# A change to a kernel

A Trainium2 kernel in Tile. Each change is traced through the code before it is run; then its result is given, and at the end why.

## The inputs

From the reference program:

~~~python
kernel_name = 'mk_adaln_ffn_d2_seqx_r8_230b3b'
~~~

The reference program's inputs, by name, type and shape:

~~~text
x: float32 [8, 256, 128]
itok_B_0_2: int32 [8]
itok_B_0_8: int32 [8]
L0_cond_W1: float32 [128, 32]
L0_cond_b1: float32 [32]
L0_cond_v: float32 [32]
L0_ffn_gate_weight: float32 [8, 128]
L0_ffn_w1: float32 [8, 512, 128]
L0_ffn_b1: float32 [8, 512]
L0_ffn_w2: float32 [8, 128, 512]
L0_ffn_b2: float32 [8, 128]
L1_cond_W1: float32 [10, 128, 32]
L1_cond_b1: float32 [10, 32]
L1_cond_W2: float32 [10, 32, 128]
L1_cond_b2: float32 [10, 128]
L1_cond_gamma: float32 [10, 128]
L1_cond_beta: float32 [10, 128]
L1_ffn_gate_w: float32 [128, 8]
L1_ffn_w1: float32 [8, 128, 512]
L1_ffn_b1: float32 [8, 512]
L1_ffn_w2: float32 [8, 512, 128]
L1_ffn_b2: float32 [8, 128]
L1_ffn_gamma: float32 [128]
L1_ffn_beta: float32 [128]
~~~

## The kernel

This version passes the check below. Parts that the changes do not touch are left out, as marked.

~~~python
import itertools
from collections import deque
from contextlib import ExitStack
import concourse.bass as bass
import concourse.tile as tile
from concourse import mybir
from concourse.masks import make_identity
from concourse._compat import with_exitstack
F32 = mybir.dt.float32
I32 = mybir.dt.int32
BF16 = mybir.dt.bfloat16
AF = mybir.ActivationFunctionType
ALU = mybir.AluOpType
AX = mybir.AxisListType
SYNC = mybir.DependencyInfo(mybir.DependencyClass.Sync, mybir.DependencyReason.DATA)
SP, PE, DVE = mybir.EngineType.SP, mybir.EngineType.PE, mybir.EngineType.DVE
ACT, POOL = mybir.EngineType.Activation, mybir.EngineType.Pool
PSUM = bass.MemoryType.PSUM
DRAM = bass.MemoryType.DRAM
B, S, D = 8, 256, 128
P = 128
NT = B * S // P
NG = 4
GT = NT // NG
GN = GT * P
UNITS = [(0, 0, 4), (1, 0, 4), (2, 0, 4), (3, 0, 2), (3, 2, 2)]
NU = len(UNITS)
SLOTS = {2: 17, 3: 21, 4: 39}
E, HC = 8, 4
A = 32
LANE = 64
NL = 10
KTH = 4 * 128 * 6 - 1
NEG = -1.0e30
LN_EPS = 1.0e-5
NSCR = 15
RCAP = NT * P
ROWS = E * RCAP
ROW_BITS = 15
RW = D + 2
NSLOT = SLOTS[NU - 1]
SURE = 36
EARLY = 6
FIRST = 4
CLASSES = 3
SETTLED = max(SLOTS[NU - 2] + E, 4 * EARLY + E - 1)
SETTLED_FIRST = max(SLOTS[NU - 2] + E, 4 * FIRST + E - 1)
PLACED = SURE - 4
LATE = B - EARLY
assert PLACED >= SETTLED and LATE * 2 == GT
NOWHERE = 1 << 20
SEARCH = 16
SEARCH_GAP = 3
CHAIN_GAP = 5
GATES_GAP = 16
DRAIN = 4
LEAD = 5
FORWARD = 3
PRIMED = 3
AHEAD = 2
TOGETHER = 4
C_W1 = 0
C_G0 = C_W1 + A
C_G1 = C_G0 + E
C_B10 = C_G1 + E
C_B20 = C_B10 + E * HC
C_B11 = C_B20 + E
C_B21 = C_B11 + E * HC
C_LG = C_B21 + E
C_LB = C_LG + 1
NCOL = C_LB + 1
XW = D + E + 1
def halves(u):
    g, o, nt = UNITS[u]
    b = (g * GT + o) // 2
    return (b, b + 1) if nt == GT else (b, b)
@with_exitstack
def tile_adaln_ffn_d2(ctx: ExitStack, tc: tile.TileContext, x, ptype, lang, cols, b1v,
                      w10, w20, w11d, w21d, lw1, lw2, lgb, out):
    nc = tc.nc
    xv = x.rearrange("(g b) (p u) d -> g b p u d", b=2, u=2)
    const = ctx.enter_context(tc.tile_pool(name="const", bufs=1))
    first = ctx.enter_context(tc.tile_pool(name="first", bufs=E))
    keep = ctx.enter_context(tc.tile_pool(name="keep", bufs=NG))
    work = ctx.enter_context(tc.tile_pool(name="work", bufs=2))
    small = ctx.enter_context(tc.tile_pool(name="small", bufs=4))
    dram = ctx.enter_context(tc.tile_pool(name="dram", bufs=1, space=DRAM))
    psb = ctx.enter_context(tc.tile_pool(name="psb", bufs=4, space=PSUM))
    psy = ctx.enter_context(tc.tile_pool(name="psy", bufs=2, space=PSUM))
    pss = ctx.enter_context(tc.tile_pool(name="pss", bufs=2, space=PSUM))
    xg, xp = [], []
    for g in range(NG):
        xg.append(keep.tile([P, GT, XW], F32, tag="xg", name=f"xg{g}"))
        xp.append(work.tile([P, 2, S], F32, tag="scr", name=f"xp{g}", bufs=NSCR))
    ptb = const.tile([P, B], I32, name="ptb")
    lgi = const.tile([P, B], I32, name="lgi")
    col = const.tile([P, NCOL], F32, name="col")
    bva = const.tile([A, 2], F32, name="bva")
    ident = const.tile([P, P], F32, name="ident")
    beginning = ExitStack()
    beginning.enter_context(tc.manual_schedule(engines={PE, DVE, ACT, POOL}))
    ones = const.tile([P, P], F32, name="ones")
    nc.vector.memset(ones, 1.0)
    make_identity(nc, ident)
    used = const.tile([P, E], F32, name="used")
    nc.vector.memset(used, 0.0)
    nc.gpsimd.dma_start(out=col, in_=cols)
    nc.gpsimd.dma_start(out=ptb, in_=ptype.partition_broadcast(P))
    for g in range(NG - 1):
        for i, queue in enumerate((nc.sync, nc.scalar)):
            queue.dma_start(out=xp[g][:, i, :], in_=xv[g, i].rearrange("p u d -> p (u d)"))
    nc.sync.dma_start(out=bva, in_=b1v)
    nc.scalar.dma_start(out=xp[NG - 1], in_=xv[NG - 1].rearrange("b p u d -> p b (u d)"))
    nc.sync.dma_start(out=lgi, in_=lang.partition_broadcast(P))
    for g in range(NG):
        for i in range(2):
            nc.sync.dma_start(out=xg[g][:, 2 * i:2 * i + 2, :D], in_=xv[g, i])
    w10s, w20s = [], []
    for e in range(E):
        t = first.tile([P, HC * P], F32, tag="w1", name=f"w10_{e}")
        nc.sync.dma_start(out=t, in_=w10[e])
        w10s.append(t)
        t = first.tile([P, HC, D], F32, tag="w2", name=f"w20_{e}")
        nc.sync.dma_start(out=t, in_=w20[e])
        w20s.append(t)
    for g in range(NG):
        nc.gpsimd.memset(xg[g][:, :, XW - 1:], 1.0)
    of_tile = const.tile([P, 2, 2], F32, name="of_tile")
    nc.gpsimd.memset(of_tile, 1.0)
    for sign, last in ((1, 0), (-1, A - 1)):
        nc.gpsimd.affine_select(out=of_tile, in_=of_tile, pattern=[[-sign * A, 2], [-2 * sign * A, 2]],
                                compare_op=ALU.is_ge, fill=0.0, base=last, channel_multiplier=sign)
    hide = work.tile([P, HC, GN], F32, tag="hT", name="hide")[:, :3, :]
    nc.vector.memset(hide, 0.0)
    for i, (sign, keeps) in enumerate(((-1, ALU.is_ge), (1, ALU.is_ge), (1, ALU.not_equal))):
        nc.gpsimd.affine_select(out=hide[:, i, :], in_=hide[:, i, :],
                                pattern=[[sign, 2], [-sign, 2], [-2 * sign, P]], compare_op=keeps, fill=NEG,
                                base=0, channel_multiplier=2 * sign)
    at_home = const.tile([P, B], F32, name="at_home")
# ... lines 140 to 142 left out
    jrow = const.tile([P, 2], F32, name="jrow")
    nc.gpsimd.iota(jrow, pattern=[[1, 2]], base=0, channel_multiplier=2,
                   allow_small_or_imprecise_dtypes=True)
    ptf = const.tile([P, B], F32, name="ptf")
    nc.gpsimd.tensor_copy(ptf, ptb)
    e0 = const.tile([P, B], F32, name="e0")
    nc.gpsimd.tensor_scalar(e0, ptf, 0.0, None, ALU.is_equal)
    e1 = const.tile([P, B], F32, name="e1")
    nc.gpsimd.tensor_scalar(e1, ptf, 1.0, None, ALU.is_equal)
    kind = const.tile([P, B], I32, name="kind")
# ... lines 153 to 158 left out
    for u, (g, o, nt) in enumerate(UNITS):
        la = const.tile([LANE + A + 1, D + 1], F32, name=f"lw2_{u}")
        las.append(la)
        for i, b in enumerate(halves(u)):
            if nt == GT or not i:
                t = const.tile([P, A], F32, name=f"lw1_{b}")
                nc.sync.dma_start(out=t, in_=lw1[bass.ds(langs[b] * P, P), :])
                lws.append(t)
            nc.sync.dma_start(out=la[i * LANE:i * LANE + A + 1, :], in_=lw2[bass.ds(langs[b] * (A + 1), A + 1), :])
            if nt == GT or not i:
                t = const.tile([P, 2 * D], F32, name=f"lgb_{b}")
                nc.sync.dma_start(out=t, in_=lgb[bass.ds(langs[b], 1), :].rearrange("o w -> (o w)").partition_broadcast(P))
                lgs.append(t)
    logit = const.tile([P, E, NT], F32, name="logit")
    xT, poolT, resid, gd0 = {}, {}, {}, {}
    done = set()
    def scratch(name):
        return work.tile([P, 2, S], F32, tag="scr", name=name, bufs=NSCR)
    front = work.tile([P, HC, GN], F32, tag="hT", name="front").rearrange("p c n -> p (c n)")
# ... lines 178 to 180 left out
    idle = pss.tile([P, GN], F32, tag="sm", name="idle")
    def pass_time(n, weights, rhs):
        for _ in range(n):
            nc.tensor.matmul(idle[:, :rhs.shape[1]], lhsT=weights, rhs=rhs, start=True, stop=True)
    pass_time(6, ones, ones)
    vw = small.tile([P, 2, A], F32, tag="sl", name="vw", bufs=1)
    nc.vector.memset(vw, 0.0)
    bv = const.tile([P, 2], F32, name="bv")
    def turned_tokens(g):
        tp = psb.tile([P, GT, P], F32, tag="big", name=f"xTp{g}")
        for t in range(GT):
            nc.tensor.transpose(tp[:, t, :], xp[g][:, t // 2, t % 2 * P:(t % 2 + 1) * P], ident)
        xT[g] = keep.tile([P, GN], F32, tag="xT", name=f"xT{g}")
        (nc.scalar.copy if g < NG - 1 else nc.vector.tensor_copy)(xT[g], tp.rearrange("p t d -> p (t d)"))
    units, inner, gps = {}, {}, {}
    def products(g):
        units[g] = psb.tile([P, P], F32, tag="big", name=f"units{g}")
        for t in range(GT):
            nc.tensor.matmul(units[g][t * A:(t + 1) * A, :], lhsT=col[:, C_W1:C_W1 + A],
                             rhs=xT[g][:, t * P:(t + 1) * P], start=True, stop=True)
    def bent(g):
        inner[g] = const.tile([P, P], F32, name=f"inner{g}")
        nc.scalar.activation(inner[g], units[g], AF.Tanh, bias=bv[:, 0:1])
    gates_at, gates_of = {}, {}
    def gate_logits(g):
        gates_at[g] = psb.tile([P, P], F32, tag="big", name=f"g0p{g}")
        for t in range(GT):
            nc.tensor.matmul(gates_at[g][t * A:(t + 1) * A, :], lhsT=col[:, C_G0:C_G0 + A],
                             rhs=xT[g][:, t * P:(t + 1) * P], start=True, stop=True)
    def gates_down(g):
        gates_of[g] = work.tile([P, P], F32, tag="gT", name=f"g0s{g}")
        nc.scalar.copy(gates_of[g], gates_at[g])
    def gates_turned(g, space):
        gates_at[g] = space[0].tile([P, GT, A], F32, tag=space[1], name=f"g0t{g}")
        nc.tensor.transpose(gates_at[g].rearrange("p t c -> p (t c)"), gates_of[g], ident)
    def taken(g):
        nc.scalar.copy(xg[g][:, :, D:D + E], gates_at[g][:, :, :E])
    sp = pss.tile([P, S], F32, tag="sm", name="scp")
    def scores(groups):
        for u in range(2):
            for g in groups:
                nc.tensor.matmul(sp[g * A:(g + 1) * A, :].rearrange("b (p u) -> b p u", u=2)[:, :, u],
                                 lhsT=vw[:, u, :], rhs=inner[g], start=True, stop=True)
# ... lines 224 to 227 left out
    bvp = psy.tile([P, 2], F32, tag="y", name="bvp")
# ... lines 229 to 245 left out
    out8 = const.tile([P, 3], F32, name="out8")
    for i, flag in enumerate((e0, e1)):
        own = small.tile([P, B], F32, tag="own", name=f"own{i}", bufs=2)
# ... lines 249 to 252 left out
    cnt = const.tile([P, 2, B], F32, name="cnt")
    def places(jt):
        c1 = small.tile([P, 2], F32, tag="c1", name=f"c1_{jt}")
        nc.vector.tensor_scalar(c1[:, 0:1], jrow[:, jt:jt + 1], float(2 - S), None, ALU.add)
        nc.vector.tensor_scalar(c1[:, 1:2], jrow[:, jt:jt + 1], -1.0, 1.0, ALU.mult, ALU.add)
        nc.vector.tensor_scalar(cnt[:, jt, :], e0, c1[:, 0:1], float(S - 1), ALU.mult, ALU.add)
        nc.vector.scalar_tensor_tensor(cnt[:, jt, :], e1, c1[:, 1:2], cnt[:, jt, :], ALU.mult, ALU.add)
    def table(b):
        return nc.values_load(kind[0:1, b:b + 1], engines=(DVE,), min_val=0, max_val=2,
                              skip_runtime_bounds_check_because="2 - 2 e0 - e1, of flags")
    tables = {0: table(0)}
    places(0)
    slp = psy.tile([P, NG, 2, 2], F32, tag="y", name="slp")
# ... lines 266 to 268 left out
    sl = const.tile([P, NG, 2, 2], F32, name="sl")
# ... lines 270 to 284 left out
    tops = [psb.tile([P, S], F32, tag="big", name="top0"), pss.tile([P, S], F32, tag="sm", name="top1")]
    idle = pss.tile([P, GN], F32, tag="sm", name="idle2")
    for g in range(1, NG):
        pair = psb.tile([P, 2, S], F32, tag="big", name=f"tops{g}")
# ... lines 289 to 298 left out
    def probs(b):
        g, i = b // 2, b % 2
        m = scratch(f"probs{b}")
        at = tables.pop(b) if b in tables else table(b)
        nc.vector.tensor_tensor(m, hide[:, bass.ds(at, 1), :].rearrange("p k (t j) -> p (k t) j", t=2),
                                tops[b].unsqueeze(1).to_broadcast([P, 2, S]), ALU.subtract)
        for lt in range(2):
            nc.scalar.activation(m[:, lt, :], m[:, lt, :], AF.Exp, bias=sl[:, g, lt, i:i + 1])
        masks[b] = m
    pooled = {}
    def pool(b, space):
        m, g, i = masks[b], b // 2, b % 2
        pp = space[0].tile([P, 2, XW], F32, tag=space[1], name=f"poolp{b}")
        for jt in range(2):
            for lt in range(2):
                nc.tensor.matmul(pp[:, jt, :], lhsT=m[:, lt, jt * P:(jt + 1) * P], rhs=xg[g][:, 2 * i + lt, :],
                                 start=(lt == 0), stop=(lt == 1))
        pooled[b] = pp
    def scaled(b):
        pp = pooled[b]
        rs = small.tile([P, 2], F32, tag="rs", name=f"rs{b}")
        nc.vector.tensor_tensor(rs, pp[:, :, XW - 1], cnt[:, :, b], ALU.mult)
        nc.vector.reciprocal(rs, rs)
        pooled[b] = scratch(f"pooled{b}")[:, :, :D]
        nc.vector.tensor_tensor(pooled[b], pp[:, :, :D], rs.unsqueeze(2).to_broadcast([P, 2, D]), ALU.mult)
        nc.vector.tensor_tensor(logit.rearrange("p e t -> p t e")[:, 2 * b:2 * b + 2, :], pp[:, :, D:D + E],
                                rs.unsqueeze(2).to_broadcast([P, 2, E]), ALU.mult)
    def turned(g, space):
        tp = space[0].tile([P, GT, P], F32, tag=space[1], name=f"poolTp{g}")
        for t in range(GT):
            nc.tensor.transpose(tp[:, t, :], pooled[2 * g + t // 2][:, t % 2, :], ident)
        poolT[g] = keep.tile([P, GN], F32, tag="poolT", name=f"poolT{g}")
        nc.vector.tensor_copy(poolT[g], tp.rearrange("p t d -> p (t d)"))
        done.add(("pool", g))
# ... lines 333 to 336 left out
    BIG, Y, SM = (psb, "big"), (psy, "y"), (pss, "sm")
# ... lines 338 to 349 left out
    def poolings():
        pool(7, SM)
        for b in (2, 3, 7):
            scaled(b)
        yield
        yield
        for g in range(1, NG):
            turned(g, SM)
            yield
            yield
    nhalf = const.tile([P, GT], F32, name="nhalf")
    begin = nc.gpsimd.memset(nhalf, -0.5)
    tc.add_manual_dep(begin.ins, apart.ins.name, SYNC, reason="leaves the vector engine its port until then")
    rank = const.tile([P, E], F32, name="rank")
    nc.gpsimd.iota(rank, pattern=[[-1, E]], base=E, channel_multiplier=0,
                   allow_small_or_imprecise_dtypes=True)
    tri = const.tile([P, P], BF16, name="tri")
# ... lines 367 to 369 left out
    one16 = const.tile([P, P], BF16, name="one16")
    nc.gpsimd.memset(one16, 1.0)
    eoff = const.tile([P, E], F32, name="eoff")
    nc.gpsimd.iota(eoff, pattern=[[RCAP, E]], base=0, channel_multiplier=0,
                   allow_small_or_imprecise_dtypes=True)
    dest = const.tile([P, 2, NT], I32, name="dest")
    nc.gpsimd.iota(dest.rearrange("p s (n t) -> p s n t", t=2), pattern=[[1, 2], [4 * P, B], [2, 2]], base=0,
                   channel_multiplier=4)
    full = const.tile([P, NT], F32, name="full")
    nc.gpsimd.iota(full, pattern=[[P, NT]], base=P, channel_multiplier=0,
                   allow_small_or_imprecise_dtypes=True)
    begun = const.tile([P, NT], F32, name="begun")
    nc.gpsimd.iota(begun, pattern=[[P, NT]], base=1, channel_multiplier=0,
                   allow_small_or_imprecise_dtypes=True)
    upto = const.tile([P, E, E], F32, name="upto")
# ... lines 385 to 387 left out
    kth = const.tile([P, NSLOT], F32, name="kth")
    nc.gpsimd.iota(kth, pattern=[[1, NSLOT]], base=0, channel_multiplier=0,
                   allow_small_or_imprecise_dtypes=True)
    empty = work.tile([P, GT, RW], F32, tag="zr", name="empty", bufs=4)
    nc.gpsimd.memset(empty, 0.0)
    steps = const.tile([P, SEARCH + 1, 3], I32, name="steps")
# ... lines 394 to 403 left out
    nowhere = const.tile([P, GT], F32, name="nowhere")
    nc.gpsimd.memset(nowhere, float(NOWHERE))
    has = [const.tile([LANE + A + 1, S], F32, name=f"ha{i}") for i in range(2)]
# ... lines 407 to 410 left out
    b2p = pss.tile([E, P], F32, tag="sm", name="b2p")
    nc.tensor.transpose(b2p, col[:, C_B21:C_B21 + E], ident)
    b2r = const.tile([E, P], F32, name="b2r")
    nc.vector.tensor_copy(b2r, b2p)
    def rows_to_dram(src, n, name):
        tp = pss.tile([P, P], F32, tag="sm", name=f"gTp_{name}")
        nc.tensor.transpose(tp[:n, :], src, ident)
        ts = work.tile([P, P], F32, tag="gT", name=f"gT_{name}")
        nc.vector.tensor_copy(ts[:n, :], tp[:n, :])
        d = dram.tile([n, P], F32, name=f"gd_{name}")
        nc.gpsimd.dma_start(out=d, in_=ts[:n, :])
        return d
    def threshold():
        lflat = logit.rearrange("p e t -> p (e t)")
        def below(values, name):
            n = values.shape[1]
            c = small.tile([P, 3], BF16, tag="kc", name=f"kc_{name}")
            for i in range(n):
                flags = small.tile([P, P], BF16, tag="flags", name=f"fl_{name}_{i}", bufs=2)
                with nc.allow_low_precision("counts up to 128, which bf16 holds exactly"):
                    nc.vector.tensor_scalar(flags, lflat, values[:, i:i + 1], None, ALU.is_lt, ALU.add,
                                            accum_out=c[:, i:i + 1])
            tot = pss.tile([P, 3], F32, tag="sm", name=f"kt_{name}")
            nc.tensor.matmul(tot[:, :n], lhsT=one16, rhs=c[:, :n], start=True, stop=True)
            return tot[:, :n]
        tot = below(steps.bitcast(F32)[:, SEARCH, 0:1], "s")
        found = small.tile([P, 1], I32, tag="found", name="found_s")
        nc.vector.tensor_scalar(found, tot, float(KTH), -1.0, ALU.is_gt, ALU.mult)
        for k, low in enumerate((*range(29, 0, -2), 0)):
            n = 3 if low else 1
            trial = small.tile([P, 3], I32, tag="tr", name=f"tr_{low}")[:, :n]
# ... lines 442 to 445 left out
            ok = small.tile([P, 3], F32, tag="ok", name=f"ok_{low}")[:, :n]
            up = small.tile([P, 1], F32, tag="up", name=f"up_{low}")
            nc.vector.tensor_scalar(ok, tot, float(KTH), None, ALU.is_le, ALU.add, accum_out=up)
            bits = small.tile([P, 1], I32, tag="bits", name=f"bits_{low}")
            nc.vector.tensor_scalar(bits, up, float(1 << low), None, ALU.mult)
            after = small.tile([P, 1], I32, tag="found", name=f"found_{low}")
            nc.vector.tensor_tensor(after, found, bits, ALU.bitwise_xor)
            found = after
        gate = const.tile([P, P], F32, name="gate")
# ... lines 455 to 458 left out
    def tokens_first(src, nt, name):
        tp = pss.tile([P, GT, P], F32, tag="sm", name=name)
        for t in range(nt):
            nc.tensor.transpose(tp[:, t, :], src[:, t * P:(t + 1) * P], ident)
        return tp[:, :nt, :]
    def normed(src, dst, name, wait=0):
        nt = src.shape[1]
        mv = small.tile([P, GT, 2], F32, tag="mv", name=f"mv_{name}")
        for t in range(nt):
            st = small.tile([P, 6], F32, tag="st", name=f"st_{name}_{t}")
# ... lines 469 to 472 left out
        ve = small.tile([P, GT], F32, tag="ve", name=f"ve_{name}")[:, :nt]
        nc.vector.tensor_scalar(ve, mv[:, :nt, 1], LN_EPS, None, ALU.add)
        rstd = small.tile([P, GT], F32, tag="rstd", name=f"rstd_{name}")[:, :nt]
        nc.gpsimd.tensor_tensor(rstd, ve, nhalf[:, :nt], ALU.pow)
        yield
        for _ in range(wait):
# ... lines 479 to 486 left out
    def over_experts(v):
        return v.unsqueeze(2).to_broadcast([P, v.shape[1], E])
    def top_one(v, name):
        nt = v.shape[1]
        mx = small.tile([P, GT], F32, tag="mx", name=f"mx_{name}")[:, :nt]
        nc.vector.tensor_reduce(mx, v, AX.X, ALU.max)
        s = small.tile([P, GT, E], F32, tag="s", name=f"s_{name}")[:, :nt, :]
        nc.vector.tensor_tensor(s, v, over_experts(mx), ALU.is_equal)
        nc.vector.tensor_tensor(s, s, rank.unsqueeze(1).to_broadcast([P, nt, E]), ALU.mult)
        ms = small.tile([P, GT], F32, tag="ms", name=f"ms_{name}")[:, :nt]
        nc.vector.tensor_reduce(ms, s, AX.X, ALU.max)
        oh = small.tile([P, GT, E], F32, tag="oh", name=f"oh_{name}")[:, :nt, :]
        nc.vector.tensor_tensor(oh, s, over_experts(ms), ALU.is_equal)
        return oh, mx
    xs = dram.tile([ROWS + GT * P, RW], F32, name="xs")
    ys = dram.tile([2 * NT * P, D], F32, name="ys")
    last, lists, scatters, tiles = [None], {}, [], []
    holding = const.tile([P, CLASSES - 1, E], F32, name="holding")
    b2d = dram.tile([E, P], F32, name="b2d")
    b2all = const.tile([P, E, D], F32, name="b2all")
    w21 = const.tile([P, E, HC * D], F32, name="w21")
    nc.gpsimd.tensor_copy(empty.bitcast(I32)[:, :, D], nowhere)
    nc.sync.dma_start(out=b2d, in_=b2r)
    for e in range(E):
        nc.sync.dma_start(out=w21[:, e, :], in_=w21d[e].rearrange("p c d -> p (c d)"))
    nc.sync.dma_start(out=b2all.rearrange("p e d -> p (e d)"),
                      in_=b2d.rearrange("e d -> (e d)").partition_broadcast(P))
    for n in range(EARLY, B):
        nc.sync.dma_start(out=ys[n * 4 * P:(n + 1) * 4 * P, :].rearrange("(p t) d -> p t d", t=GT), in_=empty[:, :, :D])
    rows = xs.rearrange("(p m t) c -> p m (t c)", p=P, t=GT)
    nc.sync.dma_start(out=rows, in_=empty.rearrange("p t c -> p (t c)").unsqueeze(1).to_broadcast(list(rows.shape)))
    def cumulated(f, name):
        shape = [P, CLASSES, E, E]
        c3 = small.tile(shape, F32, tag="c3", name=f"c3_{name}", bufs=1)
        nc.vector.tensor_tensor(c3, upto.unsqueeze(1).to_broadcast(shape), f.unsqueeze(2).to_broadcast(shape), ALU.mult)
        cf = small.tile([P, CLASSES, E], F32, tag="cf", name=f"cf_{name}", bufs=2)
        nc.vector.tensor_reduce(cf, c3, AX.X, ALU.add)
        for i in range(1, CLASSES):
            nc.vector.tensor_scalar(cf[:, i, :], cf[:, i, :], cf[:, i - 1, E - 1:], None, ALU.add)
        return cf
    def tiles_of(counts, edges, name, f=None):
        c2 = small.tile([P, E, NT], F32, tag="c2", name=f"c2_{name}", bufs=1)
        nc.vector.tensor_tensor(c2, counts.unsqueeze(2).to_broadcast([P, E, NT]),
                                edges.unsqueeze(1).to_broadcast([P, E, NT]), ALU.is_ge)
        if f is None:
            f = small.tile([P, E], F32, tag="f", name=f"nf_{name}", bufs=2)
        nc.vector.tensor_reduce(f, c2, AX.X, ALU.add)
        return f
    def listed(f, cf, first, k0, k1, name, skip=0):
        n, ne, counted = k1 - k0, CLASSES * E, kth[:, skip:skip + k1 - k0]
        shape = [P, n, ne]
        past = small.tile(shape, F32, tag="past", name=f"past_{name}", bufs=1)
        nc.vector.tensor_tensor(past, counted.unsqueeze(2).to_broadcast(shape),
                                cf.rearrange("p i e -> p (i e)").unsqueeze(1).to_broadcast(shape), ALU.is_ge)
        ek = small.tile([P, n], F32, tag="ek", name=f"ek_{name}", bufs=1)
# ... lines 542 to 544 left out
        step = small.tile([P, ne], F32, tag="step", name=f"step_{name}", bufs=1)
# ... lines 546 to 550 left out
        row = small.tile([P, n], F32, tag="row", name=f"row_{name}", bufs=1)
# ... lines 552 to 558 left out
        rows = const.tile([P, 2, n], I32, name=f"rows_{name}")
# ... lines 560 to 562 left out
    def adapt(u, acc):
        g, o, nt = UNITS[u]
        n, t0 = nt * P, g * GT + o
        batches = range(t0 // 2, (t0 + nt) // 2)
        x2T = work.tile([P, GN], F32, tag="x2T", name=f"x2T{u}")[:, :n]
        nc.vector.tensor_tensor(x2T, acc, xT[g][:, o * P:o * P + n], ALU.add)
        yield
        fp = tokens_first(acc, nt, f"fp{u}")
        x2 = work.tile([P, GT, D], F32, tag="x2", name=f"x2_{u}")[:, :nt, :]
# ... lines 572 to 574 left out
        hp = psb.tile([LANE + A, S], F32, tag="big", name=f"adp{u}")[:, :m]
# ... lines 576 to 582 left out
        dps = [psb.tile([P, 2, D], F32, tag="big", name=f"dp{u}_{i}") for i in range(2)]
# ... lines 584 to 588 left out
        z = work.tile([P, GT, D], F32, tag="xr", name=f"xr{u}")[:, :nt, :]
        for i in range(2):
            part = slice(i * nt // 2, (i + 1) * nt // 2)
            nc.vector.tensor_tensor(z[:, part, :], dps[i][:, :nt // 2, :], x2[:, part, :], ALU.add)
        yield
        last_unit = u == NU - 1
        yield from normed(z, z, f"l{u}", int(last_unit))
        if not last_unit:
            yield
        for i, b in enumerate(batches):
            zb = z[:, 2 * i:2 * i + 2, :]
            nc.vector.tensor_tensor(zb, zb, lgs[b][:, :D].unsqueeze(1).to_broadcast([P, 2, D]), ALU.mult)
            nc.vector.tensor_tensor(zb, zb, lgs[b][:, D:].unsqueeze(1).to_broadcast([P, 2, D]), ALU.add)
            yield
        zr = [work.tile([P, GT, RW], F32, tag="zr", name=f"zr{u}_{s}", bufs=4)[:, :nt, :] for s in range(2)]
        zn = zr[0][:, :, :D]
        yield from normed(z, zn, f"f{u}", 3 * last_unit)
        if nt == GT:
            resid[g] = keep.tile([P, GT, D], F32, tag="xT", name=f"resid{g}")
        elif not o:
            resid[g] = const.tile([P, GT, D], F32, name=f"resid{g}")
        r = resid[g][:, o:o + nt, :]
        nc.gpsimd.tensor_tensor(r, x2, z, ALU.add)
        if not last_unit:
            nc.scalar.copy(zr[1][:, :, :D], zn)
        for s in range(2):
            nc.gpsimd.tensor_copy(zr[s].bitcast(I32)[:, :, D], dest[:, s, t0:t0 + nt])
        for _ in range(CHAIN_GAP if nt == GT else not last_unit):
            yield
        zp = psb.tile([P, GT, P], F32, tag="big", name=f"znp{u}")[:, :nt, :]
        for t in range(nt):
            nc.tensor.transpose(zp[:, t, :], zn[:, t, :], ident)
        if nt == GT:
            zt = keep.tile([P, GN], F32, tag="poolT", name=f"znT{u}")
        else:
            zt = work.tile([P, n], F32, tag="znT", name=f"znT{u}", bufs=1)
        nc.vector.tensor_scalar(zt, zp.rearrange("p t d -> p (t d)"), col[:, C_LG:C_LG + 1],
                                col[:, C_LB:C_LB + 1], ALU.mult, ALU.add)
        yield
        if not last_unit:
            yield
        if nt == GT:
            lq = pss.tile([P, P], F32, tag="sm", name=f"l1q{u}")
            for t in range(nt):
                nc.tensor.matmul(lq[t * A:(t + 1) * A, :], lhsT=col[:, C_G1:C_G1 + A], rhs=zt[:, t * P:(t + 1) * P],
                                 start=True, stop=True)
            ls = work.tile([P, P], F32, tag="gT", name=f"l1s{u}")
            nc.vector.tensor_copy(ls, lq)
            yield
            yield
            lp = pss.tile([P, GT, A], F32, tag="sm", name=f"l1p{u}")
            nc.tensor.transpose(lp.rearrange("p t c -> p (t c)"), ls, ident)
            lp = lp[:, :, :E]
        else:
            lp = pss.tile([P, GT, E], F32, tag="sm", name=f"l1p{u}")[:, :nt, :]
            for t in range(nt):
                nc.tensor.matmul(lp[:, t, :], lhsT=zt[:, t * P:(t + 1) * P], rhs=col[:, C_G1:C_G1 + E],
                                 start=True, stop=True)
        lg = small.tile([P, GT, E], F32, tag="ex", name=f"lg{u}")[:, :nt, :]
        nc.vector.tensor_copy(lg, lp)
        oh1, l1 = top_one(lg, f"p{u}")
        yield
        rest = small.tile([P, GT, E], F32, tag="ex2", name=f"rest{u}")[:, :nt, :]
        nc.vector.scalar_tensor_tensor(rest, oh1, NEG, lg, ALU.mult, ALU.add)
        oh2, l2 = top_one(rest, f"q{u}")
        yield
        th = small.tile([P, GT], F32, tag="den", name=f"th{u}")[:, :nt]
        nc.vector.tensor_tensor(th, l1, l2, ALU.subtract)
        nc.scalar.activation(th, th, AF.Tanh, scale=0.5)
        if last_unit:
            tc.keep_in_program_order(nc.scalar.copy(zr[1][:, :, :D], zn))
        sel = small.tile([P, GT, E], BF16, tag="sel", name=f"sel{u}")[:, :nt, :]
        nc.vector.tensor_tensor(sel, oh1, oh2, ALU.add)
        sofar = small.tile([P, GT + 1, E], BF16, tag="sofar", name=f"sofar{u}", bufs=2)[:, :nt + 1, :]
        if u:
            nc.vector.tensor_copy(sofar[:, 0, :], last[0])
        else:
            nc.vector.memset(sofar[:, 0, :], 0.0)
        for t in range(nt):
            nc.vector.tensor_tensor(sofar[:, t + 1, :], sofar[:, t, :], sel[:, t, :], ALU.add)
        last[0] = sofar[:, nt, :]
        yield
        yield
        kp = pss.tile([P, GT + 1, E], F32, tag="sm", name=f"kp{u}")[:, :nt + 1, :]
        flat = kp.rearrange("p t e -> p (t e)")
        nc.tensor.matmul(flat, lhsT=one16, rhs=sofar.rearrange("p t e -> p (t e)"), start=True, stop=False)
        nc.tensor.matmul(flat[:, :nt * E], lhsT=tri, rhs=sel.rearrange("p t e -> p (t e)"), start=False, stop=True)
        for s in range(2):
            nc.vector.tensor_scalar(zr[s][:, :, D + 1], th, 0.5 - s, 0.5, ALU.mult, ALU.add)
        yield
        at = small.tile([P, GT, E], F32, tag="at", name=f"at_{u}")[:, :nt, :]
        nc.vector.tensor_tensor(at, kp[:, :nt, :], eoff.unsqueeze(1).to_broadcast([P, nt, E]), ALU.add)
        if u in SLOTS:
            counts = small.tile([P, E], F32, tag="counts", name=f"counts{u}", bufs=2)
            nc.vector.tensor_copy(counts, kp[:, nt, :])
        for i, n0 in enumerate((FIRST, EARLY)):
            if t0 + nt == 2 * n0:
                some = small.tile([P, E], F32, tag="some", name=f"some{i}", bufs=1)
                nc.vector.tensor_copy(some, kp[:, nt, :])
                tiles_of(some, begun, f"some{i}", holding[:, i, :])
        for s, oh in enumerate((oh1, oh2)):
            wh = small.tile([P, GT, E], F32, tag="s", name=f"wh{u}_{s}")[:, :nt, :]
            nc.vector.tensor_tensor(wh, oh, at, ALU.mult)
            pos = small.tile([P, GT], I32, tag="pos", name=f"pos{u}_{s}")[:, :nt]
            with nc.allow_low_precision("whole numbers below 2 ** 24"):
                nc.vector.tensor_reduce(pos, wh, AX.X, ALU.add)
            for t in range(nt):
                move = nc.gpsimd.indirect_dma_start(
                    out=xs, out_offset=bass.IndirectOffsetOnAxis(ap=pos[:, t:t + 1], axis=0),
                    in_=zr[s][:, t, :], in_offset=None)
                tc.declare_no_dep(move.ins, group="scattered", reason="no two tokens share a row")
                tc.add_to_no_dep_group("scattered", move.ins)
                scatters.append((u, move.ins.name))
                tc.add_to_no_dep_group(f"scattered {u}", move.ins)
                for v in range(u):
                    if v in SLOTS:
                        tc.declare_no_dep(move.ins, group=f"loads {v}", reason="full tiles get no more rows")
            yield
        if u in SLOTS:
            k0, k1 = SLOTS.get(u - 1, 0), SLOTS[u]
            f = tiles_of(counts, begun if u == NU - 1 else full, str(u))
            at2, f2, new = (small.tile([P, CLASSES, E], F32, tag=t, name=f"{t}{u}", bufs=1) for t in ("at2", "f2", "new"))
            known = [P, CLASSES - 1, E]
            nc.vector.tensor_copy(at2[:, 0, :], used)
            nc.vector.tensor_tensor(at2[:, 1:, :], f.unsqueeze(1).to_broadcast(known), holding, ALU.min)
            nc.vector.tensor_tensor(at2[:, 1:, :], at2[:, 1:, :], used.unsqueeze(1).to_broadcast(known), ALU.max)
            nc.vector.tensor_tensor(f2[:, :CLASSES - 1, :], at2[:, 1:, :], at2[:, :CLASSES - 1, :], ALU.subtract)
            nc.vector.tensor_tensor(f2[:, CLASSES - 1, :], f, at2[:, CLASSES - 1, :], ALU.subtract)
            cf = cumulated(f2, str(u))
            lists[u] = listed(f2, cf, at2, k0, min(k1, SURE), str(u))
            if u == NU - 1:
                total = const.tile([P, 1], I32, name="total")
                nc.vector.tensor_copy(total, cf[:, CLASSES - 1, E - 1:])
                tiles.append(total)
                lists[NU] = listed(f2, cf, at2, SURE, k1, "rest", SURE - k0)
            if u < NU - 1:
                nc.vector.tensor_tensor(new, cf, f2, ALU.subtract)
                nc.vector.tensor_scalar(new, new, -1.0, float(k1 - k0), ALU.mult, ALU.add)
                nc.vector.tensor_scalar(new, new, 0.0, None, ALU.max)
                nc.vector.tensor_tensor(new, new, f2, ALU.min)
                for i in range(CLASSES):
                    nc.vector.tensor_tensor(used, used, new[:, i, :], ALU.add)
    behind = deque()
    waiting = deque()
    def run(key, steps):
        yield from steps
        done.add(key)
    ready = itertools.count(-GATES_GAP)
    gates0 = []
    def pump():
        if gd0:
            n = next(ready)
            if not n:
                gates0.append(gd0[0])
            if waiting and n >= 0 and n % DRAIN == 0:
                waiting.popleft()()
        if behind:
            if next(behind[0], done) is done:
                behind.popleft()
    def finished(key):
        while key not in done:
            pump()
    def layer(name, act, sources, w1s, w2s, cb1, cb2, gates, before, then, early):
        accs, missing = {}, [E] * NU
        def accumulate(u, e, y, bias):
            g, o, nt = UNITS[u]
            n, t0 = nt * P, e * NT + g * GT + o
            gbc = work.tile([P, GN], F32, tag="gbc", name=f"gbc_{name}{u}_{e}", bufs=4)[:, :n]
            nc.sync.dma_start(out=gbc, in_=gates[0][t0:t0 + nt, :].rearrange("t p -> (t p)").partition_broadcast(P))
            begun = u in accs
            if not begun:
                accs[u] = work.tile([P, GN], F32, tag="acc", name=f"acc_{name}{u}", bufs=3)[:, :n]
            part = work.tile([P, GN], F32, tag="part", name=f"part_{name}{u}_{e}")[:, :n] if begun else accs[u]
            if bias is None:
                nc.vector.tensor_tensor(part, y, gbc, ALU.mult)
            else:
                nc.vector.scalar_tensor_tensor(part, y, bias, gbc, ALU.add, ALU.mult)
            if begun:
                nc.vector.tensor_tensor(accs[u], accs[u], part, ALU.add)
            missing[u] -= 1
            if not missing[u]:
                behind.append(run((name, u), then(u, accs[u])))
        def second(u, e, hT):
            nt = UNITS[u][2]
            n = nt * P
            yp = psy.tile([P, GN], F32, tag="y", name=f"yp_{name}{u}_{e}")[:, :n]
            for c in range(HC):
                nc.tensor.matmul(yp, lhsT=w2s[e][:, c, :], rhs=hT[:, c, :], start=(c == 0), stop=(c == HC - 1))
                if nt == GT or c % 2:
                    pump()
            b2 = col[:, cb2 + e:cb2 + e + 1]
            if gates:
# ... lines 781 to 786 left out
        for u, (g, o, nt) in enumerate(UNITS):
            n = nt * P
            finished((before, g))
            for e in range(E):
                hT = work.tile([P, HC, GN], F32, tag="hT", name=f"hT_{name}{u}_{e}")[:, :, :n]
                for c in range(HC):
                    hp = psb.tile([P, GN], F32, tag="big", name=f"hp_{name}{u}_{e}_{c}")[:, :n]
# ... lines 794 to 799 left out
                if due:
                    second(*due.popleft())
                due.append((u, e, hT))
        early()
        second(*due.popleft())
    def listing(k):
        return min(u for u in SLOTS if k < SLOTS[u])
    def slot(k):
        u = listing(k)
        return (lists[NU], k - SURE) if k >= SURE else (lists[u], k - SLOTS.get(u - 1, 0))
    def expert(k, *engines):
        rows, i = slot(k)
        return nc.values_load(rows[0:1, 1, i:i + 1], engines=engines, min_val=0, max_val=E - 1,
                              skip_runtime_bounds_check_because="at most E - 1, a sum of flags")
    weights = {}
    def first_products(k):
        rows, i = slot(k)
        both = nc.values_load(rows[0:1, 0, i:i + 1], engines=(SP,), min_val=0, max_val=((E - 1) << ROW_BITS) + ROWS,
                              skip_runtime_bounds_check_because="at most E - 1, and at most ROWS")
        at = (both & ((1 << ROW_BITS) - 1)).with_bounds(min_val=0, max_val=ROWS)
        ek = (both >> ROW_BITS).with_bounds(min_val=0, max_val=E - 1)
        wt = first.tile([P, HC * P], F32, tag="w1", name=f"wt{k}")
        nc.sync.dma_start(out=wt, in_=w11d.rearrange("e p w -> (e p) w")[bass.ds(ek * P, P), :])
        return at, wt
    def fetch(k):
        u = listing(k)
        for j in range(k, k + FORWARD if k == SLOTS[NU - 2] else k + 1):
            if j not in weights:
                weights[j] = first_products(j)
        at, wt = weights.pop(k)
        xt = work.tile([P, RW], F32, tag="xt", name=f"xt{k}", bufs=LEAD + 2 * AHEAD + 6)
        move = nc.sync.dma_start(out=xt, in_=xs[bass.ds(at, P), :])
        for v, name in scatters if k in (0, *SLOTS.values()) else ():
            if v <= u:
                tc.add_manual_dep(move.ins, name, SYNC, reason="rows of full tiles")
        for v in range(u + 1, NU):
            tc.declare_no_dep(move.ins, group=f"scattered {v}", reason="full tiles get no more rows")
        tc.add_to_no_dep_group(f"loads {u}", move.ins)
        return k, xt, wt
    numbers = {}
    def number(k, engine):
        if (k, engine) not in numbers:
            rows, i = slot(k)
            n = min(TOGETHER, (SLOTS[listing(k)] if k >= SURE else min(SLOTS[listing(k)], SURE)) - k)
            _, some = nc.values_load_multi_w_load_instructions(
                rows[0:1, 1, i:i + n], engines=(engine,), min_val=0, max_val=E - 1,
                skip_runtime_bounds_check_because="at most E - 1, a sum of flags")
            numbers.update(zip([(j, engine) for j in range(k, k + n)], some))
        return numbers[k, engine]
    b1all = col[:, C_B11:C_B11 + E * HC].rearrange("p (e c) -> p e c", e=E)
    def turn(k, xt, wt):
        tp = pss.tile([P, P], F32, tag="sm", name=f"xtp{k}")
        nc.tensor.transpose(tp, xt[:, :D], ident)
        xc = work.tile([P, P], F32, tag="xc", name=f"xc{k}", bufs=AHEAD + 3)
        nc.scalar.activation(xc, tp, AF.Identity, bias=col[:, C_LB:C_LB + 1], scale=col[:, C_LG:C_LG + 1])
        if k >= PLACED:
            home(k, xt)
        return k, xt, wt, xc
    def hidden(k, xt, wt, xc):
        hp = psb.tile([P, HC, P], F32, tag="big", name=f"hps{k}")
        hT = work.tile([P, HC, P], F32, tag="scr", name=f"hs{k}", bufs=NSCR)
        b2 = work.tile([P, GN], F32, tag="gbc", name=f"b2_{k}", bufs=4)[:, :D]
        nc.vector.tensor_tensor(b2, b2all[:, bass.ds(number(k, DVE), 1), :].rearrange("p o d -> p (o d)"),
                                xt[:, D + 1:D + 2].to_broadcast([P, D]), ALU.mult)
        for c in range(HC):
            nc.tensor.matmul(hp[:, c, :], lhsT=wt[:, c * P:(c + 1) * P], rhs=xc, start=True, stop=True)
        for c in range(HC):
            nc.scalar.activation(hT[:, c, :], hp[:, c, :], AF.Gelu, bias=b1all[:, bass.ds(number(k, ACT), 1), c])
        return k, xt, hT, b2
    def output(k, xt, hT, b2):
        ek = expert(k, PE)
        yp = psy.tile([P, D], F32, tag="y", name=f"yps{k}")
        for c in range(HC):
            nc.tensor.matmul(yp, lhsT=hT[:, c, :], rhs=w21[:, bass.ds(ek, 1), c * D:(c + 1) * D],
                             start=(c == 0), stop=(c == HC - 1))
        yt = first.tile([P, HC, D], F32, tag="w2", name=f"yt{k}")[:, 0, :]
        nc.vector.scalar_tensor_tensor(yt, yp, xt[:, D + 1:D + 2], b2, ALU.mult, ALU.add)
        if k >= PLACED:
            return k, yt
        move = nc.gpsimd.indirect_dma_start(
            out=ys, out_offset=bass.IndirectOffsetOnAxis(ap=xt.bitcast(I32)[:, D:D + 1], axis=0),
            in_=yt, in_offset=None, bounds_check=2 * NT * P - 1, oob_is_err=False)
        tc.declare_no_dep(move.ins, group="outputs", reason="no two outputs share a row")
        tc.add_to_no_dep_group("outputs", move.ins)
        for settled, n0, n1 in ((SETTLED_FIRST, 0, FIRST), (SETTLED, FIRST, EARLY)):
            if k >= settled:
                tc.declare_no_dep(move.ins, group=f"settled {n1}", reason="no more outputs for these batches")
            if k == settled - 1:
                for n in range(n0, n1):
                    load(n, slice(0, 2), nc.sync, f"settled {n1}")
    yv = ys.rearrange("(n p t s) d -> n p t (s d)", n=B, t=2, s=2)
    of = out.rearrange("b (p u) d -> b p u d", u=2)
    loaded = deque()
    def load(n, part, queue, group=None):
        y = work.tile([P, 2, 2 * D], F32, tag="scr", name=f"yg{n}_{part.start}", bufs=NSCR)[:, part, :]
        move = queue.dma_start(out=y, in_=yv[n, :, part, :])
        if group:
            tc.add_to_no_dep_group(group, move.ins)
        loaded.append((n, part, y))
    def add():
        n, part, y, o = taken_up()
        nc.vector.tensor_tensor(o, y[:, :, :D], o, ALU.add)
        nc.vector.tensor_tensor(o, o, y[:, :, D:], ALU.add)
        return n, o
    def taken_up():
        n, part, y = loaded.popleft()
        return n, part, y, resid[n // 2][:, n % 2 * 2:n % 2 * 2 + 2, :]
    def store(queue, n, o):
        queue.dma_start(out=of[n], in_=o)
    homes = {}
    def home(k, xt):
        even = small.tile([P, 1], I32, tag="even", name=f"even{k}", bufs=2)
        move = nc.vector.tensor_scalar(even, xt.bitcast(I32)[:, D:D + 1], -2, None, ALU.bitwise_and)
        if k < SURE:
            tc.keep_in_program_order(move)
        at = small.tile([P, 1], F32, tag="atf", name=f"atf{k}", bufs=2)
        nc.vector.tensor_copy(at, even)
        tag, bufs = (("acc", 3), ("part", 2))[k == PLACED]
        homes[k] = work.tile([P, GN], F32, tag=tag, name=f"home{k}", bufs=bufs)
        move = nc.vector.tensor_scalar(homes[k], places[0], at, None, ALU.is_equal)
        if k < SURE:
            tc.keep_in_program_order(move)
    def brought(k, yt, sums, begin, ends=0):
        for i in range(GT):
            nc.tensor.matmul(sums[i // 2][:, i % 2, :], lhsT=homes[k][:, i * P:(i + 1) * P], rhs=yt,
                             start=begin and i % 2 == 0, stop=i // 2 < ends and i % 2 == 1)
    def pairs(name):
        return [psb.tile([P, 2, D], F32, tag="big", name=f"{name}{i}") for i in range(LATE)]
    places = []
    fetched, flipped, hid = deque(), deque(), deque()
    def proceed(ahead, between=lambda: None):
        if len(flipped) > ahead:
            hid.append(hidden(*flipped.popleft()))
        between()
        if len(hid) > ahead:
            output(*hid.popleft())
    def ahead(k):
        if k < SURE:
            finished(("first", listing(k)))
            fetched.append(fetch(k))
    def early():
        for k in range(LEAD + PRIMED):
            ahead(k)
        for _ in range(PRIMED):
            flipped.append(turn(*fetched.popleft()))
    behind.append(run("poolings", poolings()))
    behind.append(run("threshold", threshold()))
    layer("first", AF.Gelu_apprx_tanh, poolT, w10s, w20s, C_B10, C_B20, gates0, "pool", adapt,
          early)
    for _ in range(AHEAD):
        hid.append(hidden(*flipped.popleft()))
    for k in range(PRIMED, SURE):
        ahead(k + LEAD)
        if k == SLOTS[NU - 2]:
            while len(flipped) > 1 or len(hid) > 1:
                proceed(1)
        if k == SETTLED - 1:
            places.append(work.tile([P, GN], F32, tag="part", name="places"))
            tc.keep_in_program_order(nc.gpsimd.iota(
                places[0], pattern=[[4 * P, LATE], [2, 2], [4, P]], base=EARLY * 4 * P, channel_multiplier=0,
                allow_small_or_imprecise_dtypes=True))
            more = nc.values_load(tiles[0][0:1, 0:1], engines=(SP, PE, DVE, ACT, POOL), min_val=0, max_val=NSLOT,
                                  skip_runtime_bounds_check_because="a count of tiles")
        flipped.append(turn(*fetched.popleft()))
        pump()
        proceed(AHEAD, pump)
    while behind:
        pump()
    ending = ExitStack()
    ending.enter_context(tc.manual_schedule(engines={PE, DVE, ACT, POOL, SP}))
    hid.append(hidden(*flipped.popleft()))
    for n in range(EARLY, B):
        load(n, slice(0, 2), nc.sync)
    store(nc.sync, *add())
    placed = [output(*hid.popleft())]
    store(nc.sync, *add())
    placed.append(output(*hid.popleft()))
    hid.append(hidden(*flipped.popleft()))
    late = pairs("late")
    store(nc.sync, *add())
    placed.append(output(*hid.popleft()))
    brought(*placed[0], late, True)
    store(nc.sync, *add())
    placed.append(output(*hid.popleft()))
    for k in range(1, SURE - PLACED):
        brought(*placed[k], late, False, LATE * (k == SURE - PLACED - 1))
    for _ in range(FIRST, EARLY):
        store(nc.sync, *add())
    lasts = [add() for _ in range(LATE)]
    for queue, (n, o), some in zip((nc.sync, nc.scalar), lasts, late):
        nc.vector.tensor_tensor(o, some, o, ALU.add)
        store(queue, n, o)
    with tc.If(more > SURE - SLOTS[NU - 2]):
        rest = pairs("rest")
        for k in range(SURE, NSLOT):
            brought(*output(*hidden(*turn(*fetch(k)))), rest, k == SURE, LATE * (k == NSLOT - 1))
        for (n, o), some in zip(lasts, rest):
            nc.vector.tensor_tensor(o, some, o, ALU.add)
            store(nc.sync, n, o)
    ending.close()
def kernel(**inputs):
    import numpy as _np
    import concourse.bacc as _bacc
    import concourse.tile as _tile
    from concourse import mybir as _mybir
    from concourse.bass_utils import run_bass_kernel_spmd as _run
    i = {k: _np.asarray(v) for k, v in inputs.items()}
    def rows(a):
        return a.reshape(E, HC, P).transpose(2, 0, 1).reshape(P, E * HC)
    cols = _np.concatenate([
        i["L0_cond_W1"], i["L0_ffn_gate_weight"].T, i["L1_ffn_gate_w"],
        rows(i["L0_ffn_b1"]), i["L0_ffn_b2"].T, rows(i["L1_ffn_b1"]), i["L1_ffn_b2"].T,
        i["L1_ffn_gamma"][:, None], i["L1_ffn_beta"][:, None]], axis=1)
    lw2 = _np.zeros((NL, A + 1, D + 1), i["L1_cond_W2"].dtype)
    lw2[:, :A, :D] = i["L1_cond_W2"]
    lw2[:, :A, D] = i["L1_cond_b1"]
    lw2[:, A, :D] = i["L1_cond_b2"]
    arrays = {
        "x": i["x"],
        "ptype": i["itok_B_0_2"],
        "lang": i["itok_B_0_8"],
        "cols": cols,
        "b1v": _np.stack([i["L0_cond_b1"], i["L0_cond_v"]], axis=1),
        "w10": i["L0_ffn_w1"].transpose(0, 2, 1),
        "w20": i["L0_ffn_w2"].transpose(0, 2, 1).reshape(E, HC, P, D).transpose(0, 2, 1, 3),
        "w11": i["L1_ffn_w1"],
        "w21": i["L1_ffn_w2"].reshape(E, HC, P, D).transpose(0, 2, 1, 3),
        "lw1": i["L1_cond_W1"].reshape(NL * D, A),
        "lw2": lw2.reshape(NL * (A + 1), D + 1),
        "lgb": _np.concatenate([i["L1_cond_gamma"], i["L1_cond_beta"]], axis=1),
    }
    nc = _bacc.Bacc("TRN2", target_bir_lowering=False, num_devices=1)
    ins, args = {}, []
    for name, a in arrays.items():
        a = _np.ascontiguousarray(a)
        ins[f"in_{name}_dram"] = a
        args.append(nc.dram_tensor(f"in_{name}_dram", a.shape, _mybir.dt.from_np(a.dtype), kind="ExternalInput").ap())
    args.append(nc.dram_tensor("out_0_dram", (B, S, D), F32, kind="ExternalOutput").ap())
    with _tile.TileContext(nc) as tc:
        tile_adaln_ffn_d2(tc, *args)
    r = _run(nc, [ins], core_ids=[0])
    return r.results[0]["out_0_dram"]
~~~

## The check

Each version is built for the chip and then run in the instruction-level simulator with its race detector on. The run must end, and the outputs must be finite and agree with the reference within bounds. A version can fail by a data race, a semaphore race, a deadlock, NaN or inf, wrong values, a read of memory that it has not written, or a refusal by the build. The simulator fills memory that was never written with NaN and refuses most reads of bytes that still belong to an earlier tile. Tile gives a tile its slot at its first write; tiles of one tag take their slots in the order in which the code first writes them, while other ready work may be reordered; a deadlock over slots is found when the kernel is built.

## Change 1, to the kernel above

~~~diff
--- before.py
+++ after.py
@@ -41,7 +41,7 @@
 NSLOT = SLOTS[NU - 1]
 SURE = 36
 EARLY = 6
-FIRST = 4
+FIRST = 5
 CLASSES = 3
 SETTLED = max(SLOTS[NU - 2] + E, 4 * EARLY + E - 1)
 SETTLED_FIRST = max(SLOTS[NU - 2] + E, 4 * FIRST + E - 1)
@@ -890,8 +890,11 @@
     yv = ys.rearrange("(n p t s) d -> n p t (s d)", n=B, t=2, s=2)
     of = out.rearrange("b (p u) d -> b p u d", u=2)
     loaded = deque()
+    brought_back = []
     def load(n, part, queue, group=None):
-        y = work.tile([P, 2, 2 * D], F32, tag="scr", name=f"yg{n}_{part.start}", bufs=NSCR)[:, part, :]
+        if not brought_back:
+            brought_back.extend(work.tile([P, 2, 2 * D], F32, tag="scr", name=f"yg{m}", bufs=NSCR) for m in range(B))
+        y = brought_back[n][:, part, :]
         move = queue.dma_start(out=y, in_=yv[n, :, part, :])
         if group:
             tc.add_to_no_dep_group(group, move.ins)
@@ -979,7 +982,8 @@
     store(nc.sync, *add())
     placed.append(output(*hid.popleft()))
     brought(*placed[0], late, True)
-    store(nc.sync, *add())
+    for _ in range(FIRST - 3):
+        store(nc.sync, *add())
     placed.append(output(*hid.popleft()))
     for k in range(1, SURE - PLACED):
         brought(*placed[k], late, False, LATE * (k == SURE - PLACED - 1))
~~~

### Trace

1. The diff, hunk by hunk.
 - `FIRST = 5`: feeds `SETTLED_FIRST`, the loop `for i, n0 in enumerate((FIRST, EARLY))` that fills `holding`, the load groups in `output`, and `range(FIRST, EARLY)` at the end.
 - `load`: eight tiles `yg0..yg7` of tag "scr" (15 bufs) are created at the first call and indexed by batch.
 - Ending: one `store(nc.sync, *add())` becomes `FIRST - 3` = 2 of them.

2. Constants. `SETTLED_FIRST = max(21 + 8, 20 + 7)` = 29, which was 29 before (max(29, 23)). `SETTLED = max(29, 31)` = 31. `PLACED` = 32, so the assert holds. At k = 28 batches 0 to 4 are loaded, and at k = 30 batch 5. Batches 6 and 7 are loaded in the ending. No index is lost or repeated.

3. Do the adds still match the loads? `loaded` gets 5 + 1 + 2 = 8 entries. The ending takes one, one, one... counted in order: the store after the loads (batch 0), the store after the first `output` (1), the store after `pairs("late")` (2), then two (3, 4), then `range(5, 6)` gives one (5), then `lasts` takes 6 and 7. That is eight pops, with `lasts` holding 6 and 7 as `zip(..., late)` needs. This closes.

4. Can the early creation of eight "scr" tiles exhaust the 15 slots? A slot is given at the first write, not at `tile()`. The writes are the DMAs `queue.dma_start(out=y, ...)`: five at k = 28, one at k = 30, two in the ending. `[:, part, :]` with `slice(0, 2)` covers the whole tile. Between them come the `hs{k}` tiles, each read by `output` a few trips later. At most 8 loads and about 3 or 4 hidden tiles are live, under 15. Each load is freed by `add`, which takes no data from a later "scr" write. No cycle appears.

5. Who fills `holding` now? It is `const.tile([P, CLASSES - 1, E])`, that is [128, 2, 8], with no memset in the printed code. Its only writer is `tiles_of(some, begun, f"some{i}", holding[:, i, :])`, under `if t0 + nt == 2 * n0`. The values of `t0 + nt` by unit are:
 - u = 0: 0 + 4 = 4
 - u = 1: 4 + 4 = 8
 - u = 2: 8 + 4 = 12
 - u = 3: 12 + 2 = 14
 - u = 4: 14 + 2 = 16

 With `EARLY` = 6 the target is 12, met at u = 2, which writes `holding[:, 1, :]`. With `FIRST` = 4 the target was 8, met at u = 1. With `FIRST` = 5 the target is 10, which no unit meets. So `holding[:, 0, :]` is never written.

6. Is that row read? For u = 2, which is in `SLOTS`, `nc.vector.tensor_tensor(at2[:, 1:, :], f.unsqueeze(1).to_broadcast(known), holding, ALU.min)` takes all of `holding`, both rows. Row 0 consists of 8 fp32 words per partition that nobody has written. `holding` is in the bufs=1 `const` pool under its own name, so no other tile's name supplies these bytes. Do the left-out parts supply them? Lines 542 to 562 are inside `listed`, which receives `f2, cf, at2`, not `holding`. The other omitted pieces before `holding = const.tile(...)` are unlikely to name it; those outside nested functions cannot. Within `adapt` the omitted lines cover the norm input and the adapter products, ahead of the gating. The passing code needed only the conditional writer, and it supplied both rows. The suspicion stands: the read meets unwritten memory on every schedule, first at u = 2.

7. What follows from it. If `min` and `max` kept the NaN, it would go into `at2[:, 1, :]`, then `f2`, `cf` and the row numbers loaded as registers. If `min` dropped the NaN instead, `at2[:, 1, :]` would become `f`, and the class of tiles meant for batches below `FIRST` would hold all full tiles. The "settled 5" exemption from dependencies would then have no basis, because outputs for batches 0 to 4 could still be written after k = 28. Both would be later consequences than the read itself.

8. Other places. The `settled` tuples are `(29, 0, 5)` and `(31, 5, 6)`; names and groups match at both uses. The extra `add` before the fourth `output` touches `resid[2]` for n = 4, written by unit 2 long before. The Vector operands keep their shapes [128, 2, 128]. Nothing here fails.

9. Weighing. The certain fault is the missing writer of `holding[:, 0, :]`, met in the list building after unit 2, well before any load or store the other hunks touch. It is a read of never-written SBUF, ranked above the NaN spread and above the possible wrong ordering. The forecast is that the simulator stops on the read of unwritten memory, with NaN on the way as the nearest alternative naming.

Verdict before the run: it reads memory that it has not written, or goes out of bounds (chance of passing: 2 in 100).

### Result

The version read memory that it had not written, or went out of bounds.

~~~text
RuntimeError: Attempt to read data for sbuf tensor holding_609 (id: 124) accessed memory that's partially uninitialized
~~~

## Trying a fix

Steps 5 and 6 found it: the partially uninitialized tensor `holding_609` is `holding`, whose row 0 lost its writer because no unit ends at tile 10. With `FIRST = 5` kept, the repair tried here supplies the exact count after tile 10, inside unit 2; a later count would overstate the first class.

~~~diff
--- before.py
+++ after.py
@@ -660,5 +660,9 @@
         sel = small.tile([P, GT, E], BF16, tag="sel", name=f"sel{u}")[:, :nt, :]
         nc.vector.tensor_tensor(sel, oh1, oh2, ALU.add)
-        sofar = small.tile([P, GT + 1, E], BF16, tag="sofar", name=f"sofar{u}", bufs=2)[:, :nt + 1, :]
+        sums = {nt: nt}
+        for n0 in (FIRST, EARLY):
+            if t0 < 2 * n0 < t0 + nt:
+                sums[2 * n0 - t0] = nt + len(sums)
+        sofar = small.tile([P, GT + 2, E], BF16, tag="sofar", name=f"sofar{u}", bufs=2)[:, :nt + len(sums), :]
         if u:
             nc.vector.tensor_copy(sofar[:, 0, :], last[0])
@@ -667,8 +671,11 @@
         for t in range(nt):
             nc.vector.tensor_tensor(sofar[:, t + 1, :], sofar[:, t, :], sel[:, t, :], ALU.add)
+        for t, at_sum in sums.items():
+            if t < nt:
+                nc.vector.tensor_copy(sofar[:, at_sum, :], sofar[:, t, :])
         last[0] = sofar[:, nt, :]
         yield
         yield
-        kp = pss.tile([P, GT + 1, E], F32, tag="sm", name=f"kp{u}")[:, :nt + 1, :]
+        kp = pss.tile([P, GT + 2, E], F32, tag="sm", name=f"kp{u}")[:, :nt + len(sums), :]
         flat = kp.rearrange("p t e -> p (t e)")
         nc.tensor.matmul(flat, lhsT=one16, rhs=sofar.rearrange("p t e -> p (t e)"), start=True, stop=False)
@@ -683,7 +690,7 @@
             nc.vector.tensor_copy(counts, kp[:, nt, :])
         for i, n0 in enumerate((FIRST, EARLY)):
-            if t0 + nt == 2 * n0:
+            if t0 < 2 * n0 <= t0 + nt:
                 some = small.tile([P, E], F32, tag="some", name=f"some{i}", bufs=1)
-                nc.vector.tensor_copy(some, kp[:, nt, :])
+                nc.vector.tensor_copy(some, kp[:, sums[2 * n0 - t0], :])
                 tiles_of(some, begun, f"some{i}", holding[:, i, :])
         for s, oh in enumerate((oh1, oh2)):
~~~

In unit 2 the extra column 5 repeats `sofar[:, 2, :]`; the ones matmul sums it over all partitions, and the `tri` matmul stops before it. Both rows of `holding` are then written before `listed`. Class 0 holds at most 20 + 7 = 27 tiles, within 29. `kp` keeps its one bank and `sofar` grows by 16 bytes. The remaining risk is a fault in the reordered loads and adds, which the stopped run never reached. Chance of passing: 85 in 100.

The patched version passed the check.

The run confirms that both rows of `holding` are now written and that the eight loads and adds pass with them; the patched version was not run on a chip. The patch cures the fault: it adds the sum over all partitions at the missing boundary and keeps `FIRST = 5` and the other hunks. It changes no dependency declaration, and in unit 2 it adds a small copy into `sofar` and a wider product, and lets the guarded write of `holding[:, 0, :]` run. No hunk was tested alone.

## Why change 1 failed

An equality guard writes only at values that the loop reaches, while the `ALU.min` in the first unit of `SLOTS` reads both rows without a condition. `FIRST = 4` protected these lines, since 8 is the end of unit 1. That every word of `holding` read here needs a writer comes from the message; the arithmetic comes from the code.

A chip could be harmed too (not run): by the code, whatever words were left in that memory would shape `at2`, `f2`, and so the expert and row lists.

The trace in hindsight. The forecast before the first run was right. Steps 5 and 6 decided it, and both hold: the unit ends recount correctly, and the message confirms the tile by naming it. Step 6 is weak where it clears the left-out lines of `listed` by its arguments, since a nested function could still name `holding`; the firmer reason is that `listed` is called after the failing read in unit 2. The patched version bears out steps 3, 4 and 8 in the simulator: eight loads against eight adds, and eight early-created "scr" tiles, pass. Step 7's spread of NaN or wrong classes was not run; the patched version writes row 0, so that consequence has no source there.

To carry over. When a constant that an equality guard compares with loop boundaries is changed, list the values the loop really reaches and check that the guarded write still happens before the unconditional read of the whole tile.
